# A change to a kernel

A Trainium2 kernel in raw Bass. Each change is traced through the code before it is run; then its result is given, and at the end why.

## The inputs

From the reference program:

~~~python
kernel_name = 'mk_adj_resnorm_d4_adj_r2_60d617'
~~~

The reference program's inputs, by name, type and shape:

~~~text
x: float32 [4096, 256]
adj: float32 [4096, 4096]
L0_gnn_W1: float32 [512, 256]
L0_gnn_b1: float32 [256]
L0_gnn_W2: float32 [512, 256]
L0_gnn_b2: float32 [256]
L1_gnn_W: float32 [8, 256, 32]
L1_gnn_b: float32 [8, 32]
L2_gnn_W1: float32 [128, 256]
L2_gnn_b1: float32 [128]
L2_gnn_W2: float32 [256, 128]
L2_gnn_b2: float32 [256]
L3_gnn_W: float32 [256, 256]
L3_gnn_b: float32 [256]
~~~

## The kernel

This version passes the check below. Parts that the changes do not touch are left out, as marked.

~~~python
from contextlib import ExitStack
import concourse.bass as bass
from concourse import mybir
F32 = mybir.dt.float32
F16 = mybir.dt.float16
F8 = mybir.dt.float8e4
U32 = mybir.dt.uint32
U8 = mybir.dt.uint8
BF16 = mybir.dt.bfloat16
I32 = mybir.dt.int32
ALU = mybir.AluOpType
ACT = mybir.ActivationFunctionType
AXX = mybir.AxisListType.X
P = 128
N = 4096
D = 256
TILES = N // P
GROUP = 512
GROUPS = N // GROUP
GT = GROUP // P
CT = 4
CHUNKS = TILES // CT
CW = CT * GROUP
GD = GT * D
KD = D // P
RAW = 4
CUT = 2
A_UP = 4096.0
F_UP = 256.0
W_UP = 1024.0
DOWN = 1.0 / (F_UP * W_UP)
LN_EPS = 1e-5
DEG_EPS = 1e-8
PAIR = 2
LOADS = CHUNKS // PAIR
CONV1, CONV2, HEADS, NORM, LAST = range(5)
LAYERS = 5
def gnn_kernel(nc, x, xT, adjT, diag, diagT, w1, w2, wh, w2a, w2b, w3, b1, b2, bh, b2a, b2b, b3, out):
# ... lines 39 to 41 left out
    with ExitStack() as ctx:
        def sb(name, shape, dt):
            return ctx.enter_context(nc.sbuf_tensor(name, shape, dt))
        def ps(name, shape):
            return ctx.enter_context(nc.psum_tensor(name, shape, F32))
        def sem(name):
            return ctx.enter_context(nc.semaphore(name))
# ... lines 49 to 58 left out
        agg = sb("agg", [P, KD, GROUP], F32)
# ... lines 60 to 71 left out
        odd_ones = sb("odd_ones", [P, 2], F32)
        odd_sum = sb("odd_sum", [P, 1], F32)
        one_value = sb("one_value", [1, 1], I32)
        w1_s = sb("w1_s", [P, 2, 2 * KD, D], F16)
        w2_s = sb("w2_s", [P, 2, 2 * KD, D], F16)
# ... lines 77 to 117 left out
        masks = nc.dram_tensor("masks", (GROUPS, LOADS, P, PAIR, CW), U8, kind="Internal").ap()
# ... lines 119 to 122 left out
        weights_set = sem("weights_set")
# ... lines 124 to 132 left out
        odd_summed = sem("odd_summed")
        one_value_set = sem("one_value_set")
        left = sem("left")
        class Signals:
            def __init__(self, way):
# ... lines 138 to 144 left out
                self.half0_done = sem(f"{way}_half0_done")
                self.half_out = [sem(f"{way}_half0_out"), sem(f"{way}_half1_out")]
                self.fhi_set = sem(f"{way}_fhi_set")
                self.flo_set = sem(f"{way}_flo_set")
# ... lines 149 to 191 left out
        def tail_of(l, g):
            if is_first(g):
                return l - 1, GROUPS - 1
            return l, g - 1
        def is_first(g):
            return isinstance(g, int) and g == 0
        def free(eng, semaphore, count):
            if not is_first(count):
                eng.wait_ge(semaphore, count)
        def steady(eng, *values):
            held = [v if isinstance(v, int) else eng.snap(eng.to_reg(v)) for v in values]
            eng.wait_ge(consts_set, 1)
            return held
        def rows(t, g):
            return t[:, bass.ds(g * GT, GT)]
        def layer(eng, s, l, group):
            group(s, l, 0)
            group(s, l, 1)
            with eng.Fori(2, GROUPS) as g:
                group(s, l, g)
        def run(eng, group, last, decided, again):
            layer(eng, by_mask, CONV1, group)
            decided()
            eng.wait_ge(one_value_set, 1)
            flag = eng.value_load(one_value[0:1, 0:1], min_val=0, max_val=1)
            with eng.If(flag == 1):
                for l in range(CONV2, LAYERS):
                    layer(eng, by_mask, l, group)
                last(by_mask, LAST, GROUPS - 1)
            with eng.Else():
                eng.drain()
                eng.nop().then_inc(left, 1)
                eng.wait_ge(left, 5)
                again()
                for l in range(LAYERS):
                    layer(eng, by_parts, l, group)
                last(by_parts, LAST, GROUPS - 1)
        def nothing():
            pass
        def summed(s, l, g, c):
            if l == CONV2:
                return s.col_step, g * (CHUNKS + 1) + c + 1
            if l == HEADS and c < CHUNKS - 1:
                return s.col_step, GROUPS * (CHUNKS + 1) + g * (TILES - 1) + (c + 1) * CT
            if l == HEADS:
                return s.col_set, GROUPS + g + 1
            return s.chunk_used, 0
        block = ctx.enter_context(nc.Block())
        @block.gpsimd
        def _(pool):
# ... lines 242 to 249 left out
            nc.gpsimd.affine_select(out=ident_up[:], in_=ident_up[:], compare_op=ALU.not_equal, fill=A_UP,
                                    base=0, pattern=[[-1, P]], channel_multiplier=1).then_inc(consts_set, 1)
            pool.wait_ge(one_value_set, 1)
            flag = pool.value_load(one_value[0:1, 0:1], min_val=0, max_val=1)
            with pool.If(flag == 0):
                pool.drain()
# ... lines 256 to 258 left out
            def load_raw(s, l, g, c):
                k = (l * GROUPS + g) * CHUNKS + c
                if s is by_mask and not (is_first(g) and c < RAW):
                    sp.wait_ge(mask_made, k - RAW + 1)
                    sp.wait_ge(equal_counted, k - RAW + 1)
                if s is by_parts and not (l == 0 and is_first(g) and c < RAW):
                    read, count = summed(s, l, g, c - RAW) if c >= RAW else summed(s, *tail_of(l, g), c + CHUNKS - RAW)
                    done, count, g = steady(sp, k - RAW + 1, count, g)
                    sp.wait_ge(s.hi_cut, done)
                    sp.wait_ge(s.lo_cut, done)
                    free(sp, read, count)
                sp.dma_start(raw[:, c % RAW, :], adjT[g, c]).then_inc(s.raw_in[c % RAW], 16)
            def store_mask(g, c):
                made, g = steady(sp, g * CHUNKS + c + 1, g)
                sp.wait_ge(mask_made, made)
                sp.dma_start(masks[g, c // PAIR, :, c % PAIR, :], mask_made_ring[:, c % RAW, :].bitcast(U8)).then_inc(
                    mask_out[c % RAW], 16)
            def load_mask(s, l, g, q):
                tl, tg = tail_of(l, g)
                if tl >= CONV2:
                    read, count = summed(s, tl, tg, (q + 1) * PAIR - 1)
                    used, count, g = steady(sp, (tl * GROUPS + tg) * CHUNKS + (q + 1) * PAIR, count, g)
                    sp.wait_ge(s.chunk_used, used)
                    free(sp, read, count)
                sp.dma_start(mask_in_ring[:, q].bitcast(U8), masks[g, q]).then_inc(mask_in[q], 16)
            def load_side(s, g):
                free(sp, s.side_lo_set, g)
                sp.dma_start(w[:].rearrange("p a b -> p (a b)").rearrange("p (k n) -> p k n", k=KD),
                             xT_t[g]).then_inc(s.side_in, 16)
            def load_x_again(s, g):
                if is_first(g):
                    sp.wait_ge(s.side_lo_set, GROUPS)
                else:
                    sp.wait_ge(s.v_set, GROUPS + g)
                sp.dma_start(x_in[:], x_t[g]).then_inc(s.x_again_in, 16)
            def store(s, g):
                sp.wait_ge(s.out_set, g + 1)
                sp.dma_start(out_t[g], u[:]).then_inc(s.out_written, 16)
            def tail(s, tl, tg, c):
                if tl == CONV1 and c == 0:
                    load_side(s, tg)
                if tl == CONV2 and c == 0:
                    load_x_again(s, tg)
                if tl == LAST and c == 5:
                    store(s, tg)
# ... lines 304 to 331 left out
            def last(s, tl, tg):
                for c in range(CHUNKS):
                    tail(s, tl, tg, c)
                sp.wait_ge(s.out_written, 16 * GROUPS)
            def decided():
                for c in range(CHUNKS - 3, CHUNKS):
                    store_mask(GROUPS - 1, c)
                sp.wait_ge(equal_counted, GROUPS * CHUNKS)
                for i in range(RAW):
                    sp.wait_ge(mask_out[i], 16 * (CHUNKS // RAW))
                for q in range(LOADS):
                    load_mask(by_mask, CONV2, 0, q)
                for i in range(RAW):
                    sp.wait_ge(mask_out[i], 16 * GROUPS * (CHUNKS // RAW))
            def again():
                for q in range(LOADS):
                    sp.wait_ge(mask_in[q], 16)
            run(sp, group, last, decided, again)
        WEIGHTS = 16 * 12
        @block.tensor
        def _(pe):
            def products(s, l, g, c, ready, count, terms):
# ... lines 354 to 358 left out
                for h in range(2):
                    if c == 0 and not (l == CONV1 and is_first(g)):
                        if h == 1:
                            steady(pe)
                        pe.wait_ge(s.half_out[h], emptied)
                    for t in range(CT):
                        m = c * CT + t
# ... lines 366 to 383 left out
            def own_features(g, j, o, start, stop):
                for n, part in enumerate((f_hi, f_lo)):
                    own = part[:, NORM % 2, bass.ds(g * GT + j, 1), 0:P].rearrange("p a b -> p (a b)")
                    last = nc.tensor.matmul(o, own, ident_up[:], start=start and n == 0, stop=stop and n == 1)
                return last
            def stream(s, l, g, c):
                k = (l * GROUPS + g) * CHUNKS + c
                def parts_ready(count):
                    pe.wait_ge(s.hi_cut, count)
                    pe.wait_ge(s.lo_cut, count)
                def made_ready(count):
                    pe.wait_ge(mask_made, count)
                def mask_ready(count):
                    pe.wait_ge(mask_in[c // PAIR], count)
                if s is by_parts:
                    upper, lower = a_hi[:, c % CUT, :], a_lo[:, c % CUT, :]
                    products(s, l, g, c, parts_ready, k + 1, [(f_hi, upper), (f_hi, lower), (f_lo, upper)])
                elif l == CONV1:
                    mask = mask_made_ring[:, c % RAW, :]
                    products(s, l, g, c, made_ready, k + 1, [(f_hi, mask), (f_lo, mask)])
                else:
                    mask = mask_in_ring[:, c // PAIR, c % PAIR, :]
                    products(s, l, g, c, mask_ready, 16 * ((l - CONV2) * GROUPS + g + 1), [(f_hi, mask), (f_lo, mask)])
            def turn_own(s, tg):
                pe.wait_ge(s.side_lo_set, 3 * GROUPS)
                free(pe, s.own_out, tg)
                for j in range(GT):
                    last = own_features(tg, j, p_turn[:, 0, j * P:(j + 1) * P], start=True, stop=True)
                last.then_inc(s.own_turned, 1)
            def turn_hidden(s, tg):
                if is_first(tg):
                    pe.wait_ge(consts_set, 3)
                pe.wait_ge(s.side_lo_set, GROUPS + tg)
                for h in range(KD):
                    for j in range(GT):
                        for part in (f_hi, f_lo):
                            own = part[:, 1, bass.ds(tg * GT + j, 1), h * P:(h + 1) * P].rearrange("p a b -> p (a b)")
                            last = nc.tensor.matmul(p_turn[:, h, j * P:(j + 1) * P], own, ident_up[:],
                                                    start=part is f_hi, stop=part is f_lo)
                last.then_inc(s.turned, 1)
            def turn_new(s, tg):
                pe.wait_ge(s.x_new, GROUPS + tg + 1)
                pe.wait_ge(s.side_lo_set, 2 * GROUPS + tg)
                for h in range(KD):
                    for j in range(GT):
                        last = nc.tensor.transpose(p_turn[:, h, j * P:(j + 1) * P], u[:, j, h * P:(h + 1) * P], ident[:])
                last.then_inc(s.turned, 1)
            def times(o, rows_hi, rows_lo, weights, start, stop):
                nc.tensor.matmul(o, rows_hi, weights[0], start=start, stop=False)
                nc.tensor.matmul(o, rows_hi, weights[1], start=False, stop=False)
                return nc.tensor.matmul(o, rows_lo, weights[0], start=False, stop=stop)
            def product(s, tl, tg):
                n = tl * GROUPS + tg
                pe.wait_ge(s.agg_lo_set, n + 1)
                free(pe, s.v_set, n)
                if tl == CONV1:
                    pe.wait_ge(weights_set, len(staged))
                if tl in (CONV1, CONV2):
                    pe.wait_ge(s.side_lo_set, n + 1)
                weights = {CONV1: w1_s, CONV2: w2_s, HEADS: wh_s, NORM: w2b_s, LAST: w3_s}[tl]
                parts = [(agg_hi, agg_lo, k) for k in range(1 if tl == NORM else KD)]
                if tl in (CONV1, CONV2):
                    parts = [(side_hi, side_lo, k) for k in range(KD)] + parts
                for j in range(GT):
                    at = slice(j * P, (j + 1) * P)
                    for i, (hi, lo, k) in enumerate(parts):
                        last = times(p_y[:, j, :], hi[:, k, at], lo[:, k, at], (weights[:, 0, i], weights[:, 1, i]),
                                     start=(i == 0), stop=(i == len(parts) - 1))
                last.then_inc(s.y_done, 1)
            def hidden(s, tg):
                pe.wait_ge(s.side_lo_set, 2 * GROUPS + tg + 1)
                free(pe, s.w_part, tg)
                for j in range(GT):
                    at = slice(j * P, (j + 1) * P)
                    for k in range(KD):
                        last = times(p_h[:, j, :], side_hi[:, k, at], side_lo[:, k, at], (w2a_s[:, 0, k], w2a_s[:, 1, k]),
                                     start=(k == 0), stop=(k == KD - 1))
                last.then_inc(s.h_done, 1)
            def columns(s, tl, tg):
                n = (tl - CONV2) * GROUPS + tg
                pe.wait_ge(s.col_set, n + 1)
                if is_first(n):
                    pe.wait_ge(consts_set, 1)
                free(pe, s.deg_set, tg if tl == CONV2 else GROUPS)
                if tl == HEADS:
                    free(pe, s.adj_r_set, tg)
                for j in range(GT):
                    last = nc.tensor.matmul(p_col[:, j:j + 1], col[:, j * P:(j + 1) * P], ones[:], start=True, stop=True)
                last.then_inc(s.col_done, 1)
            def tail(s, tl, tg, c):
                if tl in (CONV2, HEADS) and c == 0:
                    columns(s, tl, tg)
                if tl == CONV2 and c == 0:
                    turn_hidden(s, tg)
                if tl == NORM and s is by_mask and c == 0:
                    turn_own(s, tg)
                if tl >= 0 and c == (3 if tl == NORM else 2):
                    product(s, tl, tg)
                if tl == HEADS and c == 5:
                    turn_new(s, tg)
                if tl == HEADS and c == 6:
                    hidden(s, tg)
            def group(s, l, g):
                for c in range(CHUNKS):
                    stream(s, l, g, c)
                    tail(s, *tail_of(l, g), c)
            def last(s, tl, tg):
                for c in range(CHUNKS):
                    tail(s, tl, tg, c)
            def decided():
                pe.wait_ge(odd_counted, 1)
                nc.tensor.matmul(p_h[0:1, 0, 0:2], ones[:], odd_ones[:], start=True, stop=True).then_inc(odd_summed, 1)
            run(pe, group, last, decided, nothing)
        @block.scalar
        def _(act):
            def first_features(s, c):
                act.wait_ge(s.x_piece_in[c], 16)
                nc.scalar.activation(f_hi[:, 0, c * GT:(c + 1) * GT, :], xs[:, c * GT:(c + 1) * GT, :], ACT.Copy,
                                     scale=F_UP).then_inc(s.fhi_set, 1)
            def stream(s, l, g, c):
                k = (l * GROUPS + g) * CHUNKS + c
                came = 16 * ((l * GROUPS + g) * (CHUNKS // RAW) + c // RAW + 1)
                if s is by_parts:
                    act.wait_ge(s.raw_in[c % RAW], came)
                    if not (l == 0 and is_first(g) and c < CUT):
                        act.wait_ge(s.chunk_used, k - CUT + 1)
                    nc.scalar.activation(a_hi[:, c % CUT, :], raw[:, c % RAW, :], ACT.Copy, scale=A_UP).then_inc(s.hi_cut, 1)
                elif l == CONV1:
                    came, used, written, read = steady(act, came, k - RAW + 1, 16 * (g * (CHUNKS // RAW) + c // RAW), g)
                    act.wait_ge(s.raw_in[c % RAW], came)
                    if not (is_first(g) and c < RAW):
                        act.wait_ge(s.chunk_used, used)
                        act.wait_ge(mask_out[c % RAW], written)
                    if c == 0:
                        free(act, surplus_added, read)
                    nc.scalar.activation(mask_made_ring[:, c % RAW, :], raw[:, c % RAW, :].bitcast(U32), ACT.Sign,
                                         saturate=False, accum_out=counts[:, 0, c:c + 1]).then_inc(mask_made, 1)
            def cut_weights():
                act.wait_ge(weights_in, WEIGHTS)
                for stage, cut_into in staged:
                    nc.scalar.activation(cut_into[:, 0].rearrange("p k n -> p (k n)"), stage, ACT.Copy,
                                         scale=W_UP).then_inc(weights_hi_set, 1)
            def tail(s, tl, tg, c):
                if tl < 0:
                    return
                n = tl * GROUPS + tg
                wide = D if tl == NORM else GROUP
                if c == 0:
                    act.wait_ge(s.half0_done, n + 1)
                    if tl == CONV1 and is_first(tg):
                        act.wait_ge(weights_set, len(staged))
                    free(act, s.agg_lo_set, n)
                    nc.scalar.activation(agg[:, 0, 0:wide], main[0][:, 0:wide], ACT.Copy,
                                         scale=1.0 if s is by_mask else 1.0 / A_UP).then_inc(s.half_out[0], 1)
                    if s is by_mask:
                        act.wait_ge(s.chunk_used, CHUNKS * (n + 1))
                        second = agg[:, 0, D:2 * D] if tl == NORM else agg[:, 1, :]
                        nc.scalar.activation(second, main[1][:, 0:wide], ACT.Copy).then_inc(s.half_out[1], 1)
                    if tl == NORM and s is by_mask:
                        act.wait_ge(s.own_turned, tg + 1)
                        act.wait_ge(s.h_done, GROUPS)
                        act.wait_ge(s.agg_set, n)
                        nc.scalar.activation(side[:, 0, :], p_turn[:, 0, :], ACT.Copy, scale=1.0 / A_UP).then_inc(s.own_out, 1)
                if c == 1:
                    if tl == CONV1:
                        act.wait_ge(s.side_in, 16 * (tg + 1))
                        if is_first(tg):
                            act.wait_ge(weights_set, len(staged))
                        free(act, s.y_done, n)
                        nc.scalar.activation(side_hi.rearrange("p k n -> p (k n)"), w[:].rearrange("p a b -> p (a b)"),
                                             ACT.Copy, scale=F_UP).then_inc(s.side_hi_set, 1)
                    if tl == CONV2:
                        act.wait_ge(s.turned, tg + 1)
                        act.wait_ge(s.y_done, n)
                        nc.scalar.activation(side_hi, p_turn[:], ACT.Copy, scale=1.0 / A_UP).then_inc(s.side_hi_set, 1)
                    if s is by_mask:
                        act.wait_ge(s.agg_set, n + 1)
                    else:
                        act.wait_ge(s.half_out[1], n + 1)
                    free(act, s.y_done, n)
                    if tl == NORM:
                        nc.scalar.activation(agg_hi[:, 0, :], agg[:, 0, :], ACT.Copy).then_inc(s.agg_hi_set, 1)
                    else:
                        nc.scalar.activation(agg_hi[:], agg[:], ACT.Copy).then_inc(s.agg_hi_set, 1)
                if tl == CONV1 and c == 3:
                    act.wait_ge(s.v_set, n + 1)
                    nc.scalar.activation(rows(xs, tg), v[:], ACT.Relu).then_inc(s.relu_set, 1)
                    nc.scalar.activation(f_hi[:, 1, bass.ds(tg * GT, GT), :], v[:], ACT.Relu, scale=F_UP).then_inc(s.fhi_set, 1)
                if tl == CONV2 and c == 2:
                    act.wait_ge(s.root_in, tg + 1)
                    nc.scalar.activation(root[:], sums[:], ACT.Sqrt, bias=zero[:]).then_inc(s.root_set, 1)
                if tl >= CONV2 and c == (4 if tl == NORM else 3):
                    act.wait_ge(s.mv_set, (tl - CONV2) * GROUPS + tg + 1)
                    nc.scalar.activation(std[:], mv[:, :, 1:2].rearrange("p a b -> p (a b)"), ACT.Sqrt,
                                         bias=ln_eps[:]).then_inc(s.std_set, 1)
                if tl == CONV2 and c == 4:
                    act.wait_ge(s.x_new, tg + 1)
                    nc.scalar.activation(f_hi[:, 0, bass.ds(tg * GT, GT), :], rows(xs, tg), ACT.Copy,
                                         scale=F_UP).then_inc(s.fhi_set, 1)
                if tl == HEADS and c == 4:
                    act.wait_ge(s.x_new, GROUPS + tg + 1)
                    nc.scalar.activation(rows(xs, tg), u[:], ACT.Copy).then_inc(s.x_kept, 1)
                if tl == HEADS and c == 5:
                    act.wait_ge(s.turned, GROUPS + tg + 1)
                    act.wait_ge(s.y_done, 2 * GROUPS)
                    free(act, s.h_done, tg)
                    nc.scalar.activation(side_hi, p_turn[:], ACT.Copy, scale=F_UP).then_inc(s.side_hi_set, 1)
                if tl in (HEADS, NORM) and c == (6 if tl == HEADS else 5):
                    act.wait_ge(s.w_set, (tl - HEADS) * GROUPS + tg + 1)
                    wide = P if tl == HEADS else D
                    nc.scalar.activation(f_hi[:, (tl + 1) % 2, bass.ds(tg * GT, GT), 0:wide], w[:, :, 0:wide], ACT.Copy,
                                         scale=F_UP).then_inc(s.fhi_set, 1)
            def group(s, l, g):
                if l == CONV1 and is_first(g):
                    act.wait_ge(consts_set, 1)
                for c in range(CHUNKS):
                    if l == CONV1 and is_first(g):
                        first_features(s, c)
                    stream(s, l, g, c)
                    if s is by_mask and l == CONV1 and is_first(g) and c == CHUNKS - 1:
                        cut_weights()
                    tail(s, *tail_of(l, g), c)
            def last(s, tl, tg):
                for c in range(CHUNKS):
                    tail(s, tl, tg, c)
            run(act, group, last, nothing, nothing)
        @block.vector
        def _(dve):
            def cut_low(dst, src, upper, up):
                return nc.vector.scalar_tensor_tensor(out=dst, in0=src, scalar=up, in1=upper,
                                                      op0=ALU.mult, op1=ALU.subtract)
            def first_features(s, c):
                at = slice(c * GT, (c + 1) * GT)
                dve.wait_ge(s.x_piece_in[c], 16)
                dve.wait_ge(s.fhi_set, c + 1)
                cut_low(f_lo[:, 0, at, :].rearrange("p a b -> p (a b)"), xs[:, at, :].rearrange("p a b -> p (a b)"),
                        f_hi[:, 0, at, :].rearrange("p a b -> p (a b)"), F_UP).then_inc(s.flo_set, 1)
            def stream(s, l, g, c):
                k = (l * GROUPS + g) * CHUNKS + c
                came = 0
                if s is by_parts:
                    chunk = raw[:, c % RAW, :]
                    dve.wait_ge(s.raw_in[c % RAW], 16 * ((l * GROUPS + g) * (CHUNKS // RAW) + c // RAW + 1))
                    dve.wait_ge(s.hi_cut, k + 1)
                    if not (l == 0 and is_first(g) and c < CUT):
                        dve.wait_ge(s.chunk_used, k - CUT + 1)
                    cut_low(a_lo[:, c % CUT, :], chunk, a_hi[:, c % CUT, :], A_UP).then_inc(s.lo_cut, 1)
                elif l == CONV1:
                    chunk = raw[:, c % RAW, :].rearrange("p (t n) -> p t n", t=CT)
                    values = value_cols[:, bass.ds(g * GROUP, GROUP)].unsqueeze(1).to_broadcast([P, CT, GROUP])
                    scrap = colw[:, 0:CW // 2].bitcast(BF16).rearrange("p (t n) -> p t n", t=CT)
                    dve.wait_ge(s.raw_in[c % RAW], 16 * (g * (CHUNKS // RAW) + c // RAW + 1))
                    free(dve, equal_counted, k)
                    if c == 0:
                        free(dve, surplus_added, g)
                    nc.vector.scalar_tensor_tensor(out=scrap, in0=chunk, scalar=1.0, in1=values, op0=ALU.mult,
                                                   op1=ALU.is_equal,
                                                   accum_out=counts[:, 1, c:c + 1],
                                                   ).then_inc(equal_counted, 1)
                    if c == CHUNKS - 1:
                        dve.wait_ge(equal_counted, k + 1)
                        dve.wait_ge(mask_made, k + 1)
                        if is_first(g):
                            nc.vector.tensor_tensor(surplus[:], counts[:, 0, :], counts[:, 1, :], ALU.subtract).then_inc(surplus_added, 1)
                        else:
                            nc.vector.tensor_tensor(counts[:, 0, :], counts[:, 0, :], counts[:, 1, :], ALU.subtract).then_inc(surplus_found, 1)
                            dve.wait_ge(surplus_found, g)
                            nc.vector.tensor_tensor(surplus[:], surplus[:], counts[:, 0, :], ALU.add).then_inc(surplus_added, 1)
                else:
                    chunk = mask_in_ring[:, c // PAIR, c % PAIR, :]
                    came = 16 * ((l - CONV2) * GROUPS + g + 1)
                if l == CONV2:
                    n = g * (CHUNKS + 1)
                    if c == 0:
                        came, read = steady(dve, came, g) if s is by_mask else (came, g)
                        if s is by_mask:
                            dve.wait_ge(mask_in[c // PAIR], came)
                        free(dve, s.col_set, read)
                        nc.vector.tensor_copy(colw[:], chunk).then_inc(s.col_step, 1)
                    else:
                        came, before = steady(dve, came, n + c) if s is by_mask else (came, n + c)
                        if s is by_mask:
                            dve.wait_ge(mask_in[c // PAIR], came)
                        dve.wait_ge(s.col_step, before)
                        nc.vector.tensor_tensor(colw[:], colw[:], chunk, ALU.add).then_inc(s.col_step, 1)
                    if c == CHUNKS - 1:
                        dve.wait_ge(s.col_step, n + CHUNKS)
                        nc.vector.tensor_tensor(colw[:, 0:2 * GROUP], colw[:, 0:2 * GROUP], colw[:, 2 * GROUP:],
                                                ALU.add).then_inc(s.col_step, 1)
                        dve.wait_ge(s.col_step, n + CHUNKS + 1)
                        free(dve, s.col_done, g)
                        nc.vector.tensor_tensor(col[:], colw[:, 0:GROUP], colw[:, GROUP:2 * GROUP],
                                                ALU.add).then_inc(s.col_set, 1)
                if l == HEADS:
                    n = GROUPS * (CHUNKS + 1) + g * (TILES - 1)
                    dve.wait_ge(s.r_set, c + 1 if is_first(g) else GROUPS)
                    for t in range(CT):
                        m = c * CT + t
                        part = chunk[:, t * GROUP:(t + 1) * GROUP]
                        r = r_norm[:, m:m + 1]
                        came, before, read = steady(dve, came, n + m, GROUPS + g) if s is by_mask else (came, n + m, GROUPS + g)
                        if s is by_mask and t == 0:
                            dve.wait_ge(mask_in[c // PAIR], came)
                        if m == 0:
                            dve.wait_ge(s.col_set, read)
                            nc.vector.tensor_scalar(colw[:, 0:GROUP], part, r, None, ALU.mult).then_inc(s.col_step, 1)
                        elif m < TILES - 1:
                            dve.wait_ge(s.col_step, before)
                            nc.vector.scalar_tensor_tensor(out=colw[:, 0:GROUP], in0=part, scalar=r, in1=colw[:, 0:GROUP],
                                                           op0=ALU.mult, op1=ALU.add).then_inc(s.col_step, 1)
                        else:
                            dve.wait_ge(s.col_step, before)
                            dve.wait_ge(s.col_done, read)
                            nc.vector.scalar_tensor_tensor(out=col[:], in0=part, scalar=r, in1=colw[:, 0:GROUP],
                                                           op0=ALU.mult, op1=ALU.add).then_inc(s.col_set, 1)
            def bias(t):
                return t[:].unsqueeze(1).to_broadcast([P, GT, t.shape[1]])
            def inverse_root(dst, value, eps, guess, scrap, step, n, done):
                nc.vector.scalar_tensor_tensor(out=scrap, in0=value, scalar=eps, in1=guess, op0=ALU.add,
                                               op1=ALU.mult).then_inc(step, 1)
                dve.wait_ge(step, 2 * n + 1)
                nc.vector.scalar_tensor_tensor(out=scrap, in0=scrap, scalar=-0.5, in1=guess, op0=ALU.mult,
                                               op1=ALU.mult).then_inc(step, 1)
                dve.wait_ge(step, 2 * n + 2)
                nc.vector.scalar_tensor_tensor(out=dst, in0=scrap, scalar=1.5, in1=guess, op0=ALU.add,
                                               op1=ALU.mult).then_inc(done, 1)
            def norm(s, tl, tg, dst):
                n = (tl - CONV2) * GROUPS + tg
                dve.wait_ge(s.v_set, tl * GROUPS + tg + 1)
                for j in range(GT):
                    last = nc.vector.bn_stats(stats[:, j, :], v[:, j, :])
                last.then_inc(s.stats_set, 1)
                now, = steady(dve, n + 1)
                dve.wait_ge(s.stats_set, now)
                for j in range(GT):
                    last = nc.vector.bn_aggr(mv[:, j, :], stats[:, j, :])
                last.then_inc(s.mv_set, 1)
                dve.wait_ge(s.std_set, n + 1)
                nc.vector.reciprocal(guess[:], std[:]).then_inc(s.guess_set, 1)
                dve.wait_ge(s.guess_set, n + 1)
                inverse_root(rstd[:].unsqueeze(2), mv[:, :, 1:2], LN_EPS, guess[:].unsqueeze(2), scrap[:].unsqueeze(2),
                             s.newton, n, s.rstd_set)
                dve.wait_ge(s.rstd_set, n + 1)
                for j in range(GT):
# ... lines 728 to 730 left out
            def cut_w(s, tl, tg):
                wide = P if tl == HEADS else D
                dve.wait_ge(s.fhi_set, (tl + 1) * GROUPS + tg + 1)
                nc.vector.scalar_tensor_tensor(out=f_lo[:, (tl + 1) % 2, bass.ds(tg * GT, GT), 0:wide],
                                               in0=w[:, :, 0:wide], scalar=F_UP,
                                               in1=f_hi[:, (tl + 1) % 2, bass.ds(tg * GT, GT), 0:wide],
                                               op0=ALU.mult, op1=ALU.subtract).then_inc(s.flo_set, 1)
            def cut_weights():
                for i, (stage, cut_into) in enumerate(staged):
                    dve.wait_ge(weights_hi_set, i + 1)
                    cut_low(cut_into[:, 1].rearrange("p k n -> p (k n)"), stage,
                            cut_into[:, 0].rearrange("p k n -> p (k n)"), W_UP).then_inc(weights_set, 1)
            def v_from_y(first):
                return nc.vector.scalar_tensor_tensor(out=v[:], in0=p_y[:], scalar=DOWN, in1=first, op0=ALU.mult, op1=ALU.add)
            def v_from_scaled_y(scale, tg):
                for j in range(GT):
                    last = nc.vector.scalar_tensor_tensor(out=v[:, j, :], in0=p_y[:, j, :], scalar=scale[:, bass.ds(tg * GT + j, 1)],
                                                          in1=v[:, j, :], op0=ALU.mult, op1=ALU.add)
                return last
            def tail(s, tl, tg, c):
# ... lines 751 to 754 left out
                if c == 0 and s is by_parts:
# ... lines 756 to 758 left out
                    second = agg[:, 0, D:2 * D] if tl == NORM else agg[:, 1, :]
                    nc.vector.tensor_scalar(second, main[1][:, 0:wide], 1.0 / A_UP, None, ALU.mult).then_inc(s.half_out[1], 1)
                if c == 0 and s is by_mask:
                    dve.wait_ge(s.half_out[0], n + 1)
                    dve.wait_ge(s.half_out[1], n + 1)
                    value = value_cols[:, bass.ds(tg * GROUP, GROUP)]
                    if tl == NORM:
                        nc.vector.tensor_tensor(agg[:, 0, :], agg[:, 0, :], value, ALU.mult).then_inc(s.agg_part, 1)
                        dve.wait_ge(s.agg_part, tg + 1)
                        dve.wait_ge(s.own_out, tg + 1)
                        nc.vector.tensor_tensor(agg[:, 0, :], agg[:, 0, :], side[:, 0, :], ALU.add).then_inc(s.agg_set, 1)
                    else:
                        nc.vector.tensor_tensor(agg[:], agg[:], value.unsqueeze(1).to_broadcast([P, KD, GROUP]),
                                                ALU.mult).then_inc(s.agg_set, 1)
                if c == 1:
                    if tl == CONV1:
                        dve.wait_ge(s.side_hi_set, n + 1)
                        cut_low(side_lo.rearrange("p k n -> p (k n)"), w[:].rearrange("p a b -> p (a b)"),
                                side_hi.rearrange("p k n -> p (k n)"), F_UP).then_inc(s.side_lo_set, 1)
                    if tl == CONV2:
                        dve.wait_ge(s.side_hi_set, n + 1)
                        cut_low(side_lo, p_turn[:], side_hi, 1.0 / A_UP).then_inc(s.side_lo_set, 1)
                    dve.wait_ge(s.agg_hi_set, n + 1)
                    if tl == NORM:
                        nc.vector.tensor_tensor(agg_lo[:, 0, :], agg[:, 0, :], agg_hi[:, 0, :], ALU.subtract).then_inc(s.agg_lo_set, 1)
                    else:
                        nc.vector.tensor_tensor(agg_lo[:], agg[:], agg_hi[:], ALU.subtract).then_inc(s.agg_lo_set, 1)
                if tl == CONV2 and c == 1:
                    dve.wait_ge(s.col_done, tg + 1)
                    if s is by_mask:
                        nc.vector.tensor_tensor(rows(deg, tg), p_col[:, 0:GT], rows(value_rows, tg), ALU.mult).then_inc(s.deg_set, 1)
                    else:
                        nc.vector.tensor_copy(rows(deg, tg), p_col[:, 0:GT]).then_inc(s.deg_set, 1)
                    dve.wait_ge(s.deg_set, tg + 1)
                    free(dve, s.r_set, tg)
                    nc.vector.tensor_scalar(none[:], rows(deg, tg), 1.0, 0.0, ALU.add, ALU.is_equal).then_inc(s.none_set, 1)
                    nc.vector.tensor_scalar(sums[:, 1, :], rows(deg, tg), DEG_EPS, None, ALU.add)
                    dve.wait_ge(s.none_set, 2 * tg + 1)
                    nc.vector.scalar_tensor_tensor(out=sums[:, 0, :], in0=rows(deg, tg), scalar=1.0, in1=none[:],
                                                   op0=ALU.add, op1=ALU.add).then_inc(s.root_in, 1)
                if tl == CONV2 and c == 2:
                    dve.wait_ge(s.root_set, tg + 1)
                    nc.vector.reciprocal(root[:], root[:]).then_inc(s.recip_set, 1)
                    nc.vector.tensor_scalar(none[:], none[:], -1.0, 1.0, ALU.mult, ALU.add).then_inc(s.none_set, 1)
                    dve.wait_ge(s.recip_set, tg + 1)
                    inverse_root(root[:], sums[:], 0.0, root[:], root_scrap[:], s.root_newton, tg, s.root_exact)
                    dve.wait_ge(s.none_set, 2 * tg + 2)
                    dve.wait_ge(s.root_exact, tg + 1)
                    nc.vector.tensor_copy(rows(r_last, tg), root[:, 1, :])
                    nc.vector.tensor_scalar(rows(r_last_down, tg), root[:, 1, :], DOWN, None, ALU.mult)
                    nc.vector.scalar_tensor_tensor(out=rows(r_norm_down, tg), in0=root[:, 0, :], scalar=DOWN, in1=none[:],
                                                   op0=ALU.mult, op1=ALU.mult)
                    nc.vector.tensor_tensor(rows(r_norm, tg), root[:, 0, :], none[:], ALU.mult).then_inc(s.r_set, 1)
                if tl == HEADS and c == 1:
                    dve.wait_ge(s.col_done, GROUPS + tg + 1)
                    if s is by_mask:
                        nc.vector.tensor_tensor(rows(adj_r, tg), p_col[:, 0:GT], rows(value_rows, tg), ALU.mult).then_inc(s.adj_r_set, 1)
                    else:
                        nc.vector.tensor_copy(rows(adj_r, tg), p_col[:, 0:GT]).then_inc(s.adj_r_set, 1)
                if tl == CONV1 and c == 3:
                    dve.wait_ge(s.y_done, n + 1)
                    free(dve, s.fhi_set, GROUPS + tg)
                    free(dve, s.relu_set, tg)
                    v_from_y(bias(b1_s)).then_inc(s.v_set, 1)
                    dve.wait_ge(s.relu_set, tg + 1)
                    dve.wait_ge(s.fhi_set, GROUPS + tg + 1)
                    cut_low(f_lo[:, 1, at, :], xs[:, at, :], f_hi[:, 1, at, :], F_UP).then_inc(s.flo_set, 1)
                if tl == CONV2 and c == 3:
                    dve.wait_ge(s.y_done, n + 1)
                    v_from_y(bias(b2_s)).then_inc(s.y_read, 1)
                    dve.wait_ge(s.y_read, tg + 1)
                    nc.vector.scalar_tensor_tensor(out=v[:], in0=v[:], scalar=0.0, in1=rows(xs, tg), op0=ALU.max,
                                                   op1=ALU.add).then_inc(s.v_part, 1)
                    dve.wait_ge(s.v_part, tg + 1)
                    dve.wait_ge(s.x_again_in, 16 * (tg + 1))
                    nc.vector.scalar_tensor_tensor(out=v[:], in0=v[:], scalar=0.0, in1=x_in[:], op0=ALU.max,
                                                   op1=ALU.add).then_inc(s.v_set, 1)
                    norm(s, tl, tg, lambda j: xs[:, bass.ds(tg * GT + j, 1), :].rearrange("p a b -> p (a b)")).then_inc(s.x_new, 1)
                if tl == CONV2 and c == 4:
                    dve.wait_ge(s.fhi_set, 2 * GROUPS + tg + 1)
                    cut_low(f_lo[:, 0, at, :], xs[:, at, :], f_hi[:, 0, at, :], F_UP).then_inc(s.flo_set, 1)
                if tl == HEADS and c == 2:
                    dve.wait_ge(s.x_new, GROUPS + tg)
                    nc.vector.tensor_tensor(v[:], rows(xs, tg), bias(bh_s), ALU.add).then_inc(s.pre_set, 1)
                if tl == HEADS and c == 3:
                    dve.wait_ge(s.y_done, n + 1)
                    dve.wait_ge(s.pre_set, tg + 1)
                    v_from_y(v[:]).then_inc(s.v_set, 1)
                    free(dve, s.turned, GROUPS + tg)
                    free(dve, s.x_kept, tg)
                    norm(s, tl, tg, lambda j: u[:, j, :]).then_inc(s.x_new, 1)
                if tl == HEADS and c == 5:
                    dve.wait_ge(s.side_hi_set, 2 * GROUPS + tg + 1)
                    cut_low(side_lo, p_turn[:], side_hi, F_UP).then_inc(s.side_lo_set, 1)
                if tl == HEADS and c == 6:
                    dve.wait_ge(s.h_done, tg + 1)
                    dve.wait_ge(s.fhi_set, 3 * GROUPS + tg)
                    dve.wait_ge(s.flo_set, 3 * GROUPS + tg)
                    nc.vector.scalar_tensor_tensor(out=w[:, :, 0:P], in0=p_h[:], scalar=DOWN, in1=bias(b2a_s),
                                                   op0=ALU.mult, op1=ALU.add).then_inc(s.w_part, 1)
                    dve.wait_ge(s.w_part, tg + 1)
                    nc.vector.tensor_tensor(w[:, :, 0:P], w[:, :, 0:P],
                                            rows(r_norm, tg).unsqueeze(2).to_broadcast([P, GT, P]),
                                            ALU.mult).then_inc(s.w_set, 1)
                    cut_w(s, tl, tg)
                if tl == NORM and c == 2:
                    nc.vector.tensor_tensor(none[:], rows(adj_r, tg), rows(r_norm, tg), ALU.add).then_inc(s.extra_set, 1)
                    dve.wait_ge(s.extra_set, 2 * tg + 1)
                    nc.vector.tensor_tensor(none[:], none[:], rows(r_norm, tg), ALU.mult).then_inc(s.extra_set, 1)
                    dve.wait_ge(s.extra_set, 2 * tg + 2)
                    dve.wait_ge(s.x_new, 2 * GROUPS + tg)
                    for j in range(GT):
                        last = nc.vector.scalar_tensor_tensor(out=v[:, j, :], in0=b2b_s[:], scalar=none[:, j:j + 1],
                                                              in1=xs[:, bass.ds(tg * GT + j, 1), :].rearrange("p a b -> p (a b)"),
                                                              op0=ALU.mult, op1=ALU.add)
                    last.then_inc(s.pre_set, 1)
                if tl == NORM and c == 4:
                    dve.wait_ge(s.y_done, n + 1)
                    dve.wait_ge(s.pre_set, GROUPS + tg + 1)
                    v_from_scaled_y(r_norm_down, tg).then_inc(s.v_set, 1)
                    norm(s, tl, tg, lambda j: xs[:, bass.ds(tg * GT + j, 1), :].rearrange("p a b -> p (a b)")).then_inc(s.x_new, 1)
                    dve.wait_ge(s.x_new, 2 * GROUPS + tg + 1)
                    dve.wait_ge(s.fhi_set, 4 * GROUPS + tg)
                    dve.wait_ge(s.flo_set, 4 * GROUPS + tg)
                    nc.vector.tensor_tensor(w[:], rows(xs, tg), rows(r_last, tg).unsqueeze(2).to_broadcast([P, GT, D]),
                                            ALU.mult).then_inc(s.w_set, 1)
                if tl == NORM and c == 5:
                    dve.wait_ge(s.w_set, GROUPS + tg + 1)
                    cut_w(s, tl, tg)
                if tl == LAST and c == 2:
                    dve.wait_ge(s.x_new, 3 * GROUPS)
                    free(dve, s.out_set, tg)
                    nc.vector.tensor_tensor(v[:], rows(xs, tg), bias(b3_s), ALU.add).then_inc(s.pre_set, 1)
                if tl == LAST and c == 3:
                    dve.wait_ge(s.y_done, n + 1)
                    dve.wait_ge(s.pre_set, 2 * GROUPS + tg + 1)
                    v_from_scaled_y(r_last_down, tg).then_inc(s.v_set, 1)
                    dve.wait_ge(s.x_kept, GROUPS)
                    free(dve, s.out_written, 16 * tg)
                    norm(s, tl, tg, lambda j: u[:, j, :]).then_inc(s.out_set, 1)
            def group(s, l, g):
                for c in range(CHUNKS):
                    if l == CONV1 and is_first(g):
                        first_features(s, c)
                    if s is by_mask and l == CONV1 and c == 0:
                        if is_first(g):
                            dve.wait_ge(values_in, 16)
                        else:
                            dve.wait_ge(values_in, 48)
                    stream(s, l, g, c)
                    if s is by_mask and l == CONV1 and is_first(g) and c == CHUNKS - 1:
                        cut_weights()
                    tail(s, *tail_of(l, g), c)
            def last(s, tl, tg):
                for c in range(CHUNKS):
                    tail(s, tl, tg, c)
            def decided():
                dve.wait_ge(surplus_added, GROUPS)
                nc.vector.tensor_scalar(zero_rows[:], value_rows[:], 0.0, None, ALU.is_equal).then_inc(odd_step, 1)
                dve.wait_ge(odd_step, 1)
                nc.vector.tensor_reduce(odd_ones[:, 0:1], surplus[:], AXX, ALU.add)
                nc.vector.tensor_reduce(odd_ones[:, 1:2], zero_rows[:], AXX, ALU.add).then_inc(odd_counted, 1)
                dve.wait_ge(odd_summed, 1)
                nc.vector.tensor_reduce(odd_sum[0:1, :], p_h[0:1, 0, 0:2], AXX, ALU.add).then_inc(odd_step, 1)
                dve.wait_ge(odd_step, 2)
                nc.vector.tensor_scalar(one_value[:], odd_sum[0:1, :], 0.0, None, ALU.is_equal).then_inc(one_value_set, 1)
            run(dve, group, last, decided, nothing)
_INS = ["x", "xT", "adjT", "diag", "diagT", "w1", "w2", "wh", "w2a", "w2b", "w3", "b1", "b2", "bh", "b2a", "b2b", "b3"]
def kernel(x, adj, L0_gnn_W1, L0_gnn_b1, L0_gnn_W2, L0_gnn_b2, L1_gnn_W, L1_gnn_b, L2_gnn_W1, L2_gnn_b1,
           L2_gnn_W2, L2_gnn_b2, L3_gnn_W, L3_gnn_b):
    import numpy as np
    import concourse.bacc as bacc
    from concourse.bass_utils import run_bass_kernel_spmd
    x, adj = np.asarray(x), np.asarray(adj)
    heads = np.asarray(L1_gnn_W)
    data = {
        "x": x,
        "xT": x.T,
        "adjT": adj.reshape(GROUPS, GROUP, CHUNKS, CT, P).transpose(0, 2, 4, 3, 1).reshape(GROUPS, CHUNKS, P, CW),
        "diag": np.diagonal(adj),
        "diagT": np.diagonal(adj).reshape(TILES, P).T,
        "w1": np.asarray(L0_gnn_W1),
        "w2": np.asarray(L0_gnn_W2),
        "wh": heads.transpose(1, 0, 2).reshape(D, D),
        "w2a": np.asarray(L2_gnn_W1).T,
        "w2b": np.asarray(L2_gnn_W2).T,
        "w3": np.asarray(L3_gnn_W).T,
        "b1": np.asarray(L0_gnn_b1),
        "b2": np.asarray(L0_gnn_b2),
        "bh": np.asarray(L1_gnn_b).reshape(D),
        "b2a": np.asarray(L2_gnn_b1),
        "b2b": np.asarray(L2_gnn_b2),
        "b3": np.asarray(L3_gnn_b),
    }
    nc = bacc.Bacc("TRN2", target_bir_lowering=False, num_devices=1)
    arrays, args = {}, []
    for name in _INS:
        a = np.ascontiguousarray(data[name])
        arrays[f"in_{name}"] = a
        args.append(nc.dram_tensor(f"in_{name}", a.shape, mybir.dt.from_np(a.dtype), kind="ExternalInput").ap())
    args.append(nc.dram_tensor("out", (N, D), F32, kind="ExternalOutput").ap())
    gnn_kernel(nc, *args)
    r = run_bass_kernel_spmd(nc, [arrays], core_ids=[0])
    return r.results[0]["out"]
~~~

## The check

Each version is built for the chip and then run in the instruction-level simulator with its race detector on. The run must end, and the outputs must be finite and agree with the reference within bounds. A version can fail by a data race, a semaphore race, a deadlock, NaN or inf, wrong values, a read of memory that it has not written, or a refusal by the build. The simulator fills memory that was never written with NaN and refuses most reads of bytes that still belong to an earlier tile. The race detector takes semaphore waits and drains, with what follows from them, as order. Queue order serves between TensorE's matmuls and transposes, except in the row-tile case below; on another engine it does not order a compute instruction's write after an earlier compute instruction's read, whatever the distance. It also counts as data races, when nothing orders them, two engines on one PSUM bank and 32-partition quadrant, reads included; two matmuls from different row tiles of one tiling mode into one bank and quadrant; and two Pool instructions in which different Q7 cores both read or both write the same 16 partitions, the cores being counted from each operand's start partition. A wait on an engine's compute instruction covers its earlier compute instructions. Most reads of SBUF or PSUM bytes last written under another tensor's name are refused, padding included.

## Change 1, to the kernel above

~~~diff
--- before.py
+++ after.py
@@ -559,6 +559,7 @@
                     if s is by_mask:
                         act.wait_ge(s.agg_set, n + 1)
                     else:
+                        act.wait_ge(s.half_out[0], n + 1)
                         act.wait_ge(s.half_out[1], n + 1)
                     free(act, s.y_done, n)
                     if tl == NORM:
@@ -921,7 +922,7 @@
                 dve.wait_ge(odd_summed, 1)
                 nc.vector.tensor_reduce(odd_sum[0:1, :], p_h[0:1, 0, 0:2], AXX, ALU.add).then_inc(odd_step, 1)
                 dve.wait_ge(odd_step, 2)
-                nc.vector.tensor_scalar(one_value[:], odd_sum[0:1, :], 0.0, None, ALU.is_equal).then_inc(one_value_set, 1)
+                nc.vector.tensor_scalar(one_value[:], odd_sum[0:1, :], -1.0, None, ALU.is_equal).then_inc(one_value_set, 1)
             run(dve, group, last, decided, nothing)
 _INS = ["x", "xT", "adjT", "diag", "diagT", "w1", "w2", "wh", "w2a", "w2b", "w3", "b1", "b2", "bh", "b2a", "b2b", "b3"]
 def kernel(x, adj, L0_gnn_W1, L0_gnn_b1, L0_gnn_W2, L0_gnn_b2, L1_gnn_W, L1_gnn_b, L2_gnn_W1, L2_gnn_b1,
~~~

### Trace

1. The hunks.
- Hunk 1, ScalarE `tail`, `c == 1`, `by_parts` arm: adds `act.wait_ge(s.half_out[0], n + 1)` ahead of the `half_out[1]` wait. It touches `by_parts.half_out[0]`, `agg`, `agg_hi`.
- Hunk 2, VectorE `decided`: `one_value` becomes `odd_sum == -1.0` instead of `odd_sum == 0.0`. It touches `one_value`, the `If`/`Else` of `run` on four engines, `pool.If(flag == 0)`, `left`, and the `by_parts` semaphores that the `Else` arm uses.

2. Hunk 2, the value. `odd_sum` adds over all partitions the `surplus` (nonzero count minus equal-to-diagonal count) and the count of zero diagonals. Can it be -1? With a nonzero diagonal value every equal entry is nonzero, so surplus is at least 0. If every diagonal value is nonzero, a mask-shaped adjacency gives 0, a general one a positive sum. The flag is therefore 0 in both cases and `Else` runs. The added wait suggests that this path was not run before, so `by_parts` is traced as new code.

3. The handover. Each of the four engines runs `eng.drain()`, `eng.nop().then_inc(left, 1)`, `eng.wait_ge(left, 5)`. The fifth increment would come from Pool; lines 256 to 258 are left out. The Trainium skill, "PSUM — Partial Sum Buffer", warns that an increment on a trailing nop is not a completion signal; here a drain stands before it, and the check takes drains as order. Are the first pass's DMAs finished? SP's `decided` waits `mask_out[i] >= 128`, and `again()` waits `mask_in[q] >= 16` for q = 0..3. Raw loads were consumed through `mask_made` and `equal_counted` = 64. The CONV1 tail of group 7 never runs, so `load_side` of group 7 is never issued. Reloading `xs`, which the first pass overwrote with ReLU rows, depends on SP's `group`, which is left out.

4. Hunk 1. ScalarE at `c == 0` writes `agg[:, 0, 0:wide]` with `.then_inc(s.half_out[0], 1)`, and at `c == 1` reads `agg[:]`. For n = 0 it waits for 1, for n = 20 for 21, for n = 39 for 40, each met by its own instruction of the same tail. No cycle forms, and the same-engine read after write is now covered. VectorE's `agg[:, 1, :]` is covered by `half_out[1]`.

5. The `a_hi`/`a_lo` ring, CUT = 2. At k = 2 slot 0 is reused, and both writers wait `chunk_used >= 1`; at k = 319 they wait for 318. Is ScalarE's rewrite of `a_hi` ordered after VectorE's read in `cut_low`? TensorE waits `lo_cut >= k + 1` before using the chunk, so `chunk_used` follows that read. The increment itself lies in `products`, partly left out.

6. The `raw` ring, RAW = 4. For k = 4, `load_raw` waits `hi_cut`, `lo_cut >= 1`. VectorE also reads `chunk` for column sums. CONV2, g = 0, c = 4: `summed` gives `col_step >= 1`, the copy of chunk 0. Next group, c = 3: chunk 7 needs 8, the eighth increment. HEADS, g = 0, c = 4: 72 + 4 = 76, after four ops. Chunk 7 needs `col_set >= 9`, given by the m = 31 op. These counts agree. `raw_in` for k = 4 is 16·2 = 32, the second load into slot 0.

7. `agg` and `main`. ScalarE's write waits `agg_lo_set >= n`, after VectorE's read. VectorE's write of `agg[:, 1, :]` against its earlier read of `agg[:]` depends on lines 756 to 758, left out. In NORM the halves are `0:D` and `D:2*D`, disjoint. TensorE waits `half_out[h]` before overwriting `main[h]`. The `agg_hi` write waits `y_done >= n`, which follows `agg_lo_set`.

8. Remaining places. `by_parts` copies `p_col` into `deg` and `adj_r` with the same increments as `by_mask`, so `free(pe, s.deg_set, ...)` and `adj_r_set` still balance. The self term of NORM without `turn_own` would come from `own_features` inside `products`, not printed. `weights_set` reached `len(staged)` in the first pass and stays there. Scale: adjacency ×4096 in hi and lo parts, undone by `1.0 / A_UP`; F16 overflows only above about 16, and the input range is not printed. The dropped lo·lo term is small. Register pressure: both arms were already built, and one added wait is the only new instruction.

9. Weighing. No printed line gives a certain fault. The exposure is a whole path probably first run now, with the reload of `xs`, Pool's `left` increment and lines 756 to 758 unseen; a data race there ranks first among possible faults. The riskiest printed access is ScalarE's read of `agg[:, 0, :]` after its own write, closed by `act.wait_ge(s.half_out[0], n + 1)`. The fallback computes the general result, so the forecast is a pass.

Verdict before the run: it passes the check (chance of passing: 62 in 100).

### Result

The version passed the check.

## Why change 1 passed

A near version failed with a data race:

~~~text
RaceCondition: Single-core race (core 0)
READ(agg) without proper synchronization with prior op WRITE(agg) which is Activation instruction #138, but this READ is only synchronized with Activation instructions through #137.
Prior Instruction I-10880 : ACT Activation wait:S[weights_set]>=6 out=[dt.float32@agg_set:[[1024, 128], [1, 512]]] in=[dt.float32@main0_set:[[512, 128], [1, 512]], 0, 0.000244140625, 0] func=ActivationFunctionType.Copy  update:S[parts_half0_out]++1
[cut]
~~~

From that version to this one:

~~~diff
--- before.py
+++ after.py
@@ -560,4 +560,5 @@
                         act.wait_ge(s.agg_set, n + 1)
                     else:
+                        act.wait_ge(s.half_out[0], n + 1)
                         act.wait_ge(s.half_out[1], n + 1)
                     free(act, s.y_done, n)
~~~

No sum of counts reached `-1.0`, so `one_value` was 0 and the `Else` arm ran every layer `by_parts`. The message confirms the arm: I-10880 updates `parts_half0_out` and scales by 0.000244140625, which is `1.0 / A_UP`.

The weak place is `agg[:, 0, 0:wide]`. ScalarE writes it at `c == 0` and reads `agg[:]` into `agg_hi` at `c == 1`. I-10880 is that write for the first CONV1 tail, shown by its `weights_set>=6` wait. The message is cut before the reader, which is likely this copy. In the near version the copy waited on `half_out[1]`, which VectorE increments in `by_parts`, and nothing covered Activation #138.

The rule comes from the message and the check: a read needs a wait that covers the earlier write, or an explicit drain, even on the same engine. The Trainium skill, "VectorE: DVE Perf Modes", agrees, with stale same-engine reads measured on trn2 for other operands; this pair on a chip is not run.

`act.wait_ge(s.half_out[0], n + 1)` closes it, since the write itself increments that semaphore.

The original kernel passed without this line, likely because it stayed in `by_mask`. There `act.wait_ge(s.agg_set, n + 1)` follows VectorE's `dve.wait_ge(s.half_out[0], n + 1)`.

The trace in hindsight. Step 4 decided it, on step 2's finding that `Else` runs; step 9 named the same access and line.

Step 3 is false in "waits `mask_out[i] >= 128`": the final wait is `16 * GROUPS * (CHUNKS // RAW)` = 16·8·2 = 256, after an earlier wait for 32. The conclusion that the mask stores are finished stands. Step 8 is loose in "one added wait is the only new instruction": one source line is added, but `tail` is traced for groups 0 and 7 and for the loop body of each of the five `by_parts` layers, so the wait is built at fifteen places.

Steps 3, 5, 7 and 8 rested on left-out lines: Pool's `left` increment, the reload of `xs`, `products`, and VectorE's waits before writing `agg[:, 1, :]`. The pass settles these, and the F16 range doubt of step 8, for the simulator and these inputs only.

To carry over. When a change switches on a branch that earlier runs did not take, list each read in that branch and find a semaphore wait or an explicit drain covering its writer, same-engine writers included. A wait chain through another engine in the sibling branch may have been the only cover.
